# A change to a kernel

A Trainium2 kernel in raw Bass. Each change is traced through the code before it is run; then its result is given, and at the end why.

## The inputs

From the reference program:

~~~python
kernel_name = 'mk_macaron_d2_jaxref_r8_58c84e'
~~~

The reference program's inputs, by name, type and shape:

~~~text
L0_attn_x: float32 [32, 256, 128]
L0_attn_W_qkv: float32 [384, 128]
L0_attn_b_qkv: float32 [384]
L0_ffn_router_w: float32 [128, 8]
L0_ffn_w1: float32 [8, 128, 512]
L0_ffn_b1: float32 [8, 512]
L0_ffn_w2: float32 [8, 512, 128]
L0_ffn_b2: float32 [8, 128]
L0_ffn_gamma: float32 [8, 128]
L0_ffn_beta: float32 [8, 128]
L1_attn_w_q: float32 [128, 1024]
L1_attn_w_k: float32 [128, 1024]
L1_attn_w_v: float32 [128, 1024]
L1_attn_w_o: float32 [1024, 128]
L1_attn_rel_bias_table: float32 [32, 16]
L1_ffn_w_gate: float32 [352, 128]
L1_ffn_w_up: float32 [352, 128]
L1_ffn_w_down: float32 [128, 352]
~~~

## The kernel

This version passes the check below. Parts that the changes do not touch are left out, as marked.

~~~python
from contextlib import ExitStack
import numpy as np
import concourse.bass as bass
import concourse.mybir as mybir
F32 = mybir.dt.float32
F16 = mybir.dt.float16
I32 = mybir.dt.int32
U32 = mybir.dt.uint32
ALU = mybir.AluOpType
ACT = mybir.ActivationFunctionType
AX = mybir.AxisListType
P = 128
D = 128
SEQ = 256
BATCH = 32
TOKENS = BATCH * SEQ
TILES = TOKENS // P
GT = 4
GROUPS = TILES // GT
GN = GT * P
SEQ_TILES = SEQ // P
GROUP_SEQS = GN // SEQ
# ... lines 23 to 25 left out
class Memory:
    def __init__(self, nc, stack, prefix, clears=True):
        self.nc, self.stack, self.prefix = nc, stack, prefix
# ... lines 29 to 38 left out
    def sb(self, name, shape, dtype=F32):
        return self.stack.enter_context(self.nc.sbuf_tensor(self.prefix + name, shape, dtype))
    def ps(self, name, shape, dtype=F32):
        return self.stack.enter_context(self.nc.psum_tensor(self.prefix + name, shape, dtype))
    def sem(self, name):
        self.sems.append(self.stack.enter_context(self.nc.semaphore(self.prefix + name)))
        return self.sems[-1]
class Chain:
    def __init__(self, eng, sem):
        self.eng, self.sem, self.n = eng, sem, 0
# ... lines 49 to 51 left out
    def link(self, ins):
        self.n += 1
        ins.then_inc(self.sem, 1)
        self.eng.wait_ge(self.sem, self.n)
# ... lines 56 to 62 left out
def rsqrt(v, chain, y, var, t):
    rsqrt_guess(v, chain, y, var, t)
    for _ in range(NEWTON_STEPS):
        newton_step(v, chain, y, var, t)
class LayerNorm:
    def __init__(self, mem, rows, eps):
        self.rows, self.eps = rows, eps
        self.stats = mem.sb("ln_stats", [P, rows, 6])
        self.mv = mem.sb("ln_mean_var", [P, rows, 2])
        self.var = mem.sb("ln_var", [P, rows])
        self.tmp = mem.sb("ln_tmp", [P, rows])
        self.rstd = mem.sb("ln_rstd", [P, rows])
    PARTS = 2 + NEWTON_STEPS
    def statistics(self, v, chain, x, first_part=0):
# ... lines 77 to 95 left out
    def normalise(self, v, z, x):
        for r in range(self.rows):
            ins = v.tensor_scalar(z(r), x(r), self.mv[:, r, 0:1], self.rstd[:, r:r + 1], ALU.subtract, ALU.mult)
        return ins
def loop_groups(eng, first, last, body):
    if last > first:
        with eng.Fori(first, last) as i:
            body(i)
def there(i, n):
    return not isinstance(i, int) or 0 <= i + n < GROUPS
# ... lines 106 to 111 left out
def decay_attention(nc, name, x_res, ident, wqkv_dram, bqk_dram, bv_dram, decay_dram, combine):
    with ExitStack() as stack:
# ... lines 114 to 124 left out
        ln = LayerNorm(m, GT, 1e-5)
# ... lines 126 to 133 left out
        o_ps = m.ps("o_ps", [P, GT, D])
        loaded = m.sem("loaded")
        link = m.sem("link")
        stats_ready, z_ready = m.sem("stats_ready"), m.sem("z_ready")
        z_turned = m.sem("z_turned")
# ... lines 139 to 143 left out
        o_free = m.sem("o_free")
# ... lines 145 to 187 left out
        def _(act):
            def normalise(i):
                act.wait_ge(stats_ready, i + 1)
                if there(i, -1):
                    act.wait_ge(z_turned, i)
                for r in range(GT):
                    ins = act.activation(z[:, r:r + 1, :], x_res[:, bass.ds(i * GT + r, 1), :], ACT.Identity,
                                         bias=shift[:, r:r + 1], scale=ln.rstd[:, r:r + 1])
                ins.then_inc(z_ready, 1)
# ... lines 197 to 223 left out
        def _(pe):
            def turn(i):
                pe.wait_ge(z_ready, i + 1)
                if there(i, -1):
                    pe.wait_ge(zT_ready, i)
                for r in range(GT):
                    ins = pe.transpose(z_ps[:, r * P:(r + 1) * P], z[:, r, :], ident[:])
                ins.then_inc(z_turned, 1)
# ... lines 232 to 270 left out
EXPERTS = 8
D_FF = 512
CHUNKS = D_FF // P
TOP_K = 2
EXPERT_Z_SCALE = 2.0 ** 8
W1_SCALE = 2.0 ** 6
BLOCK_TILES = 2
BLOCK_ROWS = BLOCK_TILES * P
REGION = TOKENS + BLOCK_ROWS
ROW = D + 1
STEP = 8
STEPS = TILES // STEP
SET = 2
SET_TILES = SET * BLOCK_TILES
SETS = -(-(TOKENS * TOP_K // BLOCK_ROWS + EXPERTS - 1) // (2 * SET)) * 2
BLOCKS = SETS * SET
EMPTY_BLOCKS = BLOCKS - TOKENS * TOP_K // BLOCK_ROWS
EMPTY_START = EXPERTS * REGION
# ... lines 289 to 294 stand in the diff
def moe(nc, name, x_res, ident, a, dram_rows, dram_results, routes, top):
    with ExitStack() as stack:
        m = Memory(nc, stack, name)
        w = {key: m.sb(key, shape, dtype) for key, shape, dtype in (
            ("w1_high", [P, EXPERTS, CHUNKS, P], F16),
# ... lines 300 to 306 stand in the diff
        scattered, returned = ([top.sem(f"{name}{key}{b}") for b in range(2)] for key in ("scattered", "returned"))
        route_tokens(nc, name + "r_", x_res, ident, a, w, dram_rows, scattered)
        run_experts(nc, name + "e_", ident, w, dram_rows, dram_results, returned)
        return Combine(x_res, routes, dram_results)
def route_tokens(nc, name, x_res, ident, a, w, dram_rows, scattered):
    with ExitStack() as stack:
        m = Memory(nc, stack, name)
# ... lines 314 to 319 left out
        before = m.sb("before", [P, P], F16)
# ... lines 321 to 340 left out
        ln = LayerNorm(m, STEP, 1e-5)
# ... lines 342 to 351 left out
        t_ps = [m.ps(f"t_ps{b}", [P, GN]) for b in range(2)]
# ... lines 353 to 355 left out
        loaded, link = m.sem("loaded"), m.sem("link")
        stats_ready, z_ready, z_turned, zT_ready = m.sem("stats_ready"), m.sem("z_ready"), m.sem("z_turned"), m.sem("zT_ready")
# ... lines 358 to 360 left out
        carried = m.sem("carried")
        before_ready, z_doubled = m.sem("before_ready"), m.sem("z_doubled")
        weights_loaded = m.sem("weights_loaded")
        block = stack.enter_context(nc.Block())
        FIRST_LOADS = 16 * 6
        def step_pairs(eng, pair, behind_first=None):
# ... lines 367 to 369 left out
            loop_groups(eng, 1, STEPS // 2 - 1, pair)
            pair(STEPS // 2 - 1)
        def behind(j, s, n):
            return not isinstance(j, int) or 0 <= 2 * j + s + n < STEPS
        @block.sync
        def _(sp):
            sp.dma_start(router[:], a["router"]).then_inc(loaded, 16)
            sp.dma_start(expert_ids[:], a["expert_ids"].partition_broadcast(P)).then_inc(loaded, 16)
            sp.dma_start(region_start[:], a["region_start"].partition_broadcast(P)).then_inc(loaded, 16)
            sp.dma_start(before_f32[:], a["before"]).then_inc(loaded, 16)
            sp.dma_start(block_ids[:], a["block_ids"]).then_inc(loaded, 16)
            sp.dma_start(slots_f32[:], a["slots"]).then_inc(loaded, 16)
# ... lines 382 to 389 stand in the diff
                sp.dma_start(dram_rows[bass.ds(at, BLOCK_ROWS), :].rearrange("(t p) d -> p t d", p=P),
                             zeros[:, e * BLOCK_TILES:(e + 1) * BLOCK_TILES, :]).then_inc(padded, 16)
            sp.dma_start(dram_rows[EMPTY_START:EMPTY_START + EMPTY_BLOCKS * BLOCK_ROWS, :].rearrange("(t p) d -> p t d", p=P),
                         zeros[:, EXPERTS * BLOCK_TILES:SPARE_TILES, :]).then_inc(padded, 16)
            sp.wait_ge(padded, 16 * (EXPERTS + 1))
        @block.vector
        def _(v):
            chain = Chain(v, link)
            def statistics(i, first):
                ln.statistics_part(v, chain, lambda r: x_res[:, i * STEP + r, :], 0)
                if not first:
                    v.wait_ge(z_ready, i)
                ln.statistics(v, chain, None, first_part=1)
                v.scalar_tensor_tensor(shift[:], ln.mv[:, :, 0], -1.0, ln.rstd[:], ALU.mult, ALU.mult).then_inc(stats_ready, 1)
            def choose(j, s):
                i = j * 2 + s
                tiles = bass.ds(i * STEP, STEP)
# ... lines 407 to 413 left out
                v.tensor_tensor(spread[:, tiles], top[:, :, 1], top[:, :, 0], ALU.subtract).then_inc(spread_ready, 1)
# ... lines 415 to 420 left out
                v.tensor_tensor(both[:], hot[:, tiles, 0, :], hot[:, tiles, 1, :], ALU.add).then_inc(both_ready, 1)
# ... lines 422 to 432 left out
            def pair(j):
                chain.restart()
                for s in range(2):
                    if behind(j, s, 1):
                        statistics(j * 2 + s + 1, False)
                    choose(j, s)
# ... lines 439 to 480 left out
        def _(act):
            def normalise(j, s):
                i = j * 2 + s
                act.wait_ge(stats_ready, i + 1)
                if behind(j, s, -2):
                    act.wait_ge(scattered[s], j * SCATTERS)
                for r in range(STEP):
                    ins = act.activation(z[s][:, r:r + 1, 0, 0:D], x_res[:, bass.ds(i * STEP + r, 1), :], ACT.Identity,
                                         bias=shift[:, r:r + 1], scale=ln.rstd[:, r:r + 1])
                ins.then_inc(z_ready, 1)
            def second_copy(s):
                act.activation(z[s][:, :, 1, 0:D], z[s][:, :, 0, 0:D], ACT.Copy).then_inc(z_doubled, 1)
            def turned(i):
                for half in range(2):
                    act.wait_ge(z_turned, i * 2 + (half + 1))
                    act.activation(zT[:, half * GN:(half + 1) * GN], t_ps[half][:], ACT.Copy).then_inc(zT_ready, 1)
            def pair(j):
                for s in range(2):
                    normalise(j, s)
                    turned(j * 2 + s)
# ... lines 501 to 507 stand in the diff
                    act.activation(w["w1_high"][:, e, :, :], w1[:, e, :, :], ACT.Copy, scale=W1_SCALE).then_inc(w1_ready, 1)
            step_pairs(act, pair, keep_high_w1)
            act.wait_ge(spread_ready, STEPS)
            act.activation(tanh[:], spread[:], ACT.Tanh, scale=0.5).then_inc(tanh_ready, 1)
        @block.tensor
        def _(pe):
            def turn_and_route(j, s):
                i = j * 2 + s
                pe.wait_ge(z_ready, i + 1)
                for half in range(2):
                    for r in range(GT):
                        ins = pe.transpose(t_ps[half][:, r * P:(r + 1) * P], z[s][:, half * GT + r, 0, 0:D], ident[:])
                    ins.then_inc(z_turned, 1)
# ... lines 521 to 534 left out
            def pair(j):
                for s in range(2):
                    turn_and_route(j, s)
                    count_before(j * 2 + s)
# ... lines 539 to 542 left out
        def _(pool):
            def pair(j):
                for s in range(2):
                    pool.wait_ge(target_ready, j * 2 + (s + 1))
                    pool.sem_inc(carried, 1)
                    pool.wait_ge(z_doubled, j * 2 + (s + 1))
                    pool.sem_inc(carried, 1)
                    for r in range(STEP):
                        for k in range(TOP_K):
                            pool.indirect_dma_start(dram_rows, bass.IndirectOffsetOnAxis(ap=target[s][:, r, k:k + 1], axis=0),
                                                    z[s][:, r, k, :], None).then_inc(scattered[s], 16)
            step_pairs(pool, pair)
            pool.wait_ge(scattered[0], STEPS // 2 * SCATTERS)
            pool.wait_ge(scattered[1], STEPS // 2 * SCATTERS)
# ... lines 557 to 566 stand in the diff
        res = [m.sb(f"res{b}", [P, SET_TILES, D]) for b in range(2)]
        scaled = [m.sb(f"scaled{b}", [P, SET_TILES, D]) for b in range(2)]
        result = [m.sb(f"result{b}", [P, SET_TILES, D]) for b in range(2)]
        ln = LayerNorm(m, 2 * SET_TILES, 1e-6)
        t_ps = [m.ps(f"t_ps{b}", [P, BLOCK_ROWS]) for b in range(SET)]
# ... lines 572 to 578 stand in the diff
        carried = m.sem("carried")
        block = stack.enter_context(nc.Block())
# ... lines 581 to 610 stand in the diff
                    sp.dma_start(affine[q][:, b, :, :], w["affine"][:, bass.ds(e, 1), :, :].rearrange("p e a d -> p (e a) d"))\
                        .then_inc(affine_loaded[q], 16)
# ... lines 613 to 645 stand in the diff
                for half in range(HALVES):
                    if not (early(n, 1) and b == 0):
                        pe.wait_ge(h_ready, (n * SET + b) * HALVES + (half + 1 - HALVES))
                    for c in range(half * 2, half * 2 + 2):
                        high = w["w1_high"][:, bass.ds(e, 1), c, :].rearrange("p e f -> p (e f)")
                        low = w["w1_low"][:, bass.ds(e, 1), c, :].rearrange("p e f -> p (e f)")
                        pe.matmul(h_ps[half][:, c % 2, :], high, zT_high[:, b, :], start=True, stop=False)
                        pe.matmul(h_ps[half][:, c % 2, :], high, zT_low[:, b, :], start=False, stop=False)
                        ins = pe.matmul(h_ps[half][:, c % 2, :], low, zT_high[:, b, :], start=False, stop=True)
                    ins.then_inc(h_done, 1)
            def down(n, s, b, e):
                pe.wait_ge(h_ready, (n * SET + b) * HALVES + HALVES)
                if b == 0 and not early(n, 2):
                    pe.wait_ge(o_free, n - 1)
                for t in range(BLOCK_TILES):
                    for c in range(CHUNKS):
                        ins = pe.matmul(o_ps[s][:, b * BLOCK_TILES + t, :], hT[:, b, c, t * P:(t + 1) * P],
                                        w["w2"][:, bass.ds(e, 1), c, :].rearrange("p e d -> p (e d)"),
# ... lines 664 to 689 stand in the diff
                act.wait_ge(z_turned, n * SET + (b + 1))
                if not early(n, 1):
                    act.wait_ge(h_done, (n * SET + (b + 1 - SET)) * HALVES)
                act.activation(zT_high[:, b, :], t_ps[b][:], ACT.Copy, scale=EXPERT_Z_SCALE).then_inc(high_ready, 1)
            def hidden(n, b):
                e = expert(act, n, b)
                for half in range(HALVES):
                    act.wait_ge(h_done, (n * SET + b) * HALVES + (half + 1))
                    for c in range(half * 2, half * 2 + 2):
# ... lines 699 to 711 stand in the diff
                keep_high(0, b)
# ... lines 713 to 719 stand in the diff
            def keep_low(n, b):
# ... lines 721 to 731 stand in the diff
                chain.link(ins)
# ... lines 733 to 751 stand in the diff
                                                 affine[q][:, r // BLOCK_TILES, BETA, :], ALU.mult, ALU.add)
                ins.then_inc(result_ready, 1)
            def ring(j):
                chain.restart()
# ... lines 756 to 796 stand in the diff
                pool.wait_ge(slot_ready, n + 1)
                pool.sem_inc(carried, 1)
                for t in range(SET_TILES):
# ... lines 800 to 815 stand in the diff
    def __init__(self, x_res, routes, dram_results):
        self.x_res, self.gate = x_res, routes["gate"]
        self.results = dram_results[0:TOP_K * TOKENS, :].rearrange("(k t p) d -> p t k d", p=P, k=TOP_K)
    def allocate(self, m, groups):
# ... lines 820 to 823 left out
        self.carried = m.sem("carried")
    def load(self, sp, i, first):
        for r in range(GT):
            if not (isinstance(i, int) and i == 0):
                sp.wait_ge(self.landed[r], i * (16 * TOP_K))
                sp.sem_inc(self.carried, 1)
            if r == 0 and first > 0:
                sp.wait_ge(self.added, i - (first - 1))
                sp.sem_inc(self.carried, 1)
            at = bass.ds((i - first) * GT + r, 1)
            for k in range(TOP_K):
                sp.dma_start(self.got[:, at, k, :], self.results[:, bass.ds(i * GT + r, 1), k, :]).then_inc(self.landed[r], 16)
# ... lines 836 to 839 left out
    def add(self, v, i, first=0):
# ... lines 841 to 850 left out
        v.sem_inc(self.carried, 1)
FP4_BLOCK = 16
INNER = 352
INNER_CHUNKS = [(c, min(P, INNER - c)) for c in range(0, INNER, P)]
CHUNK_COUNT = len(INNER_CHUNKS)
# ... lines 856 to 862 left out
PAIR = 2
class Fp4:
# ... lines 865 to 882 left out
    def scales(self, v, chain, src):
        chain.link(self.peaks(v, src))
        return self.scales_of_peaks(v, chain)
# ... lines 886 to 900 left out
class Fp4Stream:
# ... lines 902 to 917 left out
    def scales(self, v, floor):
        return v.scalar_tensor_tensor(self.scale[:], self.peak, 1.0 / FP4_MAX, floor[:].to_broadcast([P, self.blocks]),
                                      ALU.mult, ALU.max)
    def invert(self, v):
        return v.reciprocal(self.inverse[:], self.raised[:])
    def divide(self, eng, src, part=0, parts=1):
        at, size, blocks = self.width // parts * part, self.width // parts, self.blocks // parts
# ... lines 925 to 927 left out
    def size(self, act, sized, part=0, parts=1):
        at, size = self.width // parts * part, self.width // parts
        return act.activation(sized, self.ratio[:, at:at + size], ACT.Abs, scale=STEP_SCALE)
    def round_up(self, v, sized, part=0, parts=1):
        at, size = self.width // parts * part, self.width // parts
        return v.scalar_tensor_tensor(self.steps[:, at:at + size], sized, ROUND, self.ratio[:, at:at + size], ALU.max, ALU.add)
    def round_back(self, v, sized, part=0, parts=1):
        at, size = self.width // parts * part, self.width // parts
# ... lines 936 to 939 left out
class Fp4Weights:
    HALVES = 2 * CHUNK_COUNT * P
    LOADS = 16 * (2 * CHUNK_COUNT + 1)
    def __init__(self, m, w_up_gate, w_down, ident, a):
        self.w_up_gate, self.w_down, self.ident, self.a = w_up_gate, w_down, ident, a
        self.rows = m.sb("rows", [P, self.HALVES + INNER])
        self.quant = Fp4(m, "w", self.HALVES + INNER)
        self.t_ps = [m.ps(f"w_ps{n}", [P, CHUNK_COUNT * P]) for n in range(3)]
# ... lines 948 to 964 left out
    def turn(self, pe):
        pe.wait_ge(self.quantised, 1)
        for n in range(2):
            for c in range(CHUNK_COUNT):
                col = (n * CHUNK_COUNT + c) * P
                ins = pe.transpose(self.t_ps[n][:, c * P:(c + 1) * P], self.rows[:, col:col + P], self.ident[:])
            ins.then_inc(self.turned, 1)
        for c, (at, size) in enumerate(INNER_CHUNKS):
            ins = pe.transpose(self.t_ps[2][0:size, c * P:(c + 1) * P], self.rows[:, self.HALVES + at:self.HALVES + at + size],
                               self.ident[:])
        ins.then_inc(self.turned, 1)
# ... lines 976 to 979 left out
        for c, (_, size) in enumerate(INNER_CHUNKS):
            act.activation(self.w_down[0:size, c, :], self.t_ps[2][0:size, c * P:(c + 1) * P], ACT.Copy).then_inc(self.kept, 1)
        act.wait_ge(self.kept, 2 + CHUNK_COUNT)
def fp4_ffn(nc, name, x_res, ident, w_up_gate, w_down, ln, raw_there, out_dram):
    with ExitStack() as stack:
# ... lines 985 to 994 left out
        floor = m.sb("floor", [P, 1])
        gate_ps = m.ps("gate_ps", [P, PAIR, 512])
        up_ps = m.ps("up_ps", [P, PAIR, 512])
        t_ps = m.ps("t_ps", [P, GN])
        o_ps = m.ps("o_ps", [P, GT, D])
        size_ps = m.ps("size_ps", [P, PAIR, 512])
        HALVES = GT // PAIR
        HALF_W = PAIR * INNER
        h_sizes = [size_ps[:, r % PAIR, 0:INNER] for r in range(GT)]
        quant_h = Fp4Stream(m, "h", GT * INNER, size_ps[:, 0, INNER:INNER + GT * INNER // FP4_BLOCK])
        quant_z = Fp4Stream(m, "z", GT * D, size_ps[:, 1, INNER:INNER + GT * D // FP4_BLOCK])
        link, pad_ready, stats_ready = m.sem("link"), m.sem("pad_ready"), m.sem("stats_ready")
        z_ready, z_inverted, z_divided, z_sized = m.sem("z_ready"), m.sem("z_inverted"), m.sem("z_divided"), m.sem("z_sized")
        z_rounded, zq_ready, z_turned, zqT_ready = m.sem("z_rounded"), m.sem("zq_ready"), m.sem("z_turned"), m.sem("zqT_ready")
        gate_done, up_done, silu_ready, h_ready = m.sem("gate_done"), m.sem("up_done"), m.sem("silu_ready"), m.sem("h_ready")
        h_inverted, h_divided, h_sized = m.sem("h_inverted"), m.sem("h_divided"), m.sem("h_sized")
        h_rounded, hq_ready = m.sem("h_rounded"), m.sem("hq_ready")
        h_turned, hqT_ready, o_done, o_free = m.sem("h_turned"), m.sem("hqT_ready"), m.sem("o_done"), m.sem("o_free")
        stored, carried = m.sem("stored"), m.sem("carried")
# ... lines 1014 to 1017 left out
        def _(sp):
            def store(i):
                sp.wait_ge(o_free, i + 2)
                sp.sem_inc(carried, 1)
                sp.dma_start(out_dram[:, bass.ds(i * GT, GT), :], x_res[:, bass.ds(i * GT, GT), :]).then_inc(stored, 16)
            if out_dram is not None:
                loop_groups(sp, 0, GROUPS, store)
                sp.wait_ge(stored, 16 * GROUPS)
        @block.vector
        def _(v):
# ... lines 1028 to 1040 left out
            def hidden(i, half):
                v.wait_ge(up_done, i * HALVES + (half + 1))
                v.wait_ge(silu_ready, i * HALVES + (half + 1))
                if there(i, -1):
                    v.wait_ge(h_divided, (i - 1) * HALVES + (half + 1))
                at = half * HALF_W
                v.tensor_tensor(h[:, at:at + HALF_W].rearrange("p (r n) -> p r n", n=INNER), silu[:],
                                up_ps[:, :, 0:INNER], ALU.mult).then_inc(h_ready, 1)
            def h_scales(i):
                v.wait_ge(h_ready, (i + 1) * HALVES)
# ... lines 1051 to 1062 stand in the diff
                    quant_h.round_back(v, h_sizes[r], r, GT).then_inc(h_rounded, 1)
            def add_output(i):
                v.wait_ge(o_done, i + 1)
                xg = x_res[:, bass.ds(i * GT, GT), :]
                v.scalar_tensor_tensor(xg, o_ps[:], 0.5, xg, ALU.mult, ALU.add).then_inc(o_free, 1)
            def body(i):
# ... lines 1069 to 1077 stand in the diff
                    add_output(i - 2)
                if there(i, 2):
                    z_scales(i + 2)
            v.sem_inc(o_free, 1)
            chain.restart()
            chain.link(v.memset(floor[:], FP4_FLOOR))
            if not raw_there:
                ln.raw(v, 0, TILES, x_res)
            chain.link(v.memset(ln.tmp[:], 0.0))
            ln.statistics(v, chain, None, first_part=1)
            v.scalar_tensor_tensor(shift[:], ln.mv[:, :, 0], -1.0, ln.rstd[:], ALU.mult, ALU.mult).then_inc(stats_ready, 1)
            z_scales(0)
            z_round(0)
# ... lines 1091 to 1097 stand in the diff
        def _(pool):
            def z_divide(i):
                pool.wait_ge(z_inverted, i + 1)
# ... lines 1101 to 1103 left out
            def z_rescale(i):
                pool.wait_ge(z_rounded, i + 1)
                if there(i, -1):
                    pool.wait_ge(z_turned, i)
                quant_z.rescale(pool, zq[:]).then_inc(zq_ready, 1)
            def h_divide(i):
                pool.wait_ge(h_inverted, i + 1)
                for half in range(HALVES):
                    quant_h.divide(pool, h[:], half, HALVES).then_inc(h_divided, 1)
            def h_rescale(i):
# ... lines 1114 to 1116 left out
                quant_h.rescale(pool, hq[:, 0:GT * INNER]).then_inc(hq_ready, 1)
# ... lines 1118 to 1132 left out
        def _(act):
            def normalise(i):
                if there(i, -1):
                    act.wait_ge(z_divided, i)
                for r in range(GT):
                    t = bass.ds(i * GT + r, 1)
                    ins = act.activation(z[:, r * D:(r + 1) * D], x_res[:, t, :].rearrange("p t d -> p (t d)"), ACT.Identity,
                                         bias=shift[:, t], scale=ln.rstd[:, t])
                ins.then_inc(z_ready, 1)
            def z_size(i):
# ... lines 1143 to 1145 left out
                quant_z.size(act, z_sizes[:]).then_inc(z_sized, 1)
            def h_size(i, r):
                if r % PAIR == 0:
                    act.wait_ge(h_divided, i * HALVES + (r // PAIR + 1))
                if r == 1 and there(i, 2):
                    act.wait_ge(z_inverted, i + 3)
                if r >= PAIR:
                    act.wait_ge(h_rounded, i * GT + (r - PAIR + 1))
                quant_h.size(act, h_sizes[r], r, GT).then_inc(h_sized, 1)
            def z_turn(i):
                act.wait_ge(z_turned, i + 1)
                if there(i, -1):
                    act.wait_ge(up_done, i * HALVES)
                act.activation(zqT[:], t_ps[:], ACT.Copy).then_inc(zqT_ready, 1)
            def gates(i, half):
                act.wait_ge(gate_done, i * HALVES + (half + 1))
                if there(i, -1) or half > 0:
                    act.wait_ge(h_ready, i * HALVES + half)
                act.activation(silu[:], gate_ps[:, :, 0:INNER], ACT.Silu).then_inc(silu_ready, 1)
            def h_turn(i, r):
                act.wait_ge(h_turned, i * GT + (r + 1))
                act.activation(hqT[r % 2][:], t_ps[:, 0:CHUNK_COUNT * P].rearrange("p (c t) -> p c t", t=P),
                               ACT.Copy).then_inc(hqT_ready, 1)
            def finish(i):
                if not isinstance(i, int) or i >= 2:
                    h_turn(i - 2, 0)
                h_size(i - 1, 1)
            def body(i):
                if there(i, -1):
                    finish(i)
                gates(i, 1)
                if there(i, -2):
# ... lines 1178 to 1186 stand in the diff
                    normalise(i + 2)
                if there(i, -2):
                    h_turn(i - 2, 3)
# ... lines 1190 to 1192 left out
                h_size(i, 0)
            act.preload_act_table_set("silu_and_others")
            act.wait_ge(stats_ready, 1)
            normalise(0)
# ... lines 1197 to 1201 left out
            last = GROUPS - 1
# ... lines 1203 to 1211 left out
        def _(pe):
            def z_turn(i):
# ... lines 1214 to 1220 left out
                ins.then_inc(z_turned, 1)
# ... lines 1222 to 1248 left out
            def down(i, r):
                pe.wait_ge(hqT_ready, i * GT + (r + 1))
                if r == 0:
                    pe.wait_ge(o_free, i + 1)
                for c, (_, size) in enumerate(INNER_CHUNKS):
                    ins = pe.matmul(o_ps[:, r, :], hqT[r % 2][0:size, c, :], w_down[0:size, c, :],
                                    start=(c == 0), stop=(c == CHUNK_COUNT - 1))
                if r == GT - 1:
                    ins.then_inc(o_done, 1)
            def body(i):
                ahead, behind = there(i, 1), there(i, -1)
# ... lines 1260 to 1284 left out
            last = GROUPS - 1
# ... lines 1286 to 1295 left out
QUAD = 4
QUADS = HEADS // QUAD
# ... lines 1298 to 1345 left out
        link = m.sem("link")
# ... lines 1347 to 1379 left out
def bias_attention(nc, name, x_res, ident, bias, norms, a):
    with ExitStack() as stack:
# ... lines 1382 to 1404 left out
        t_ps = [m.ps(f"t_ps{b}", [P, SEQ_TILES, SEQ]) for b in range(2)]
        o_ps = [m.ps(f"o_ps{b}", [P, 2, SEQ]) for b in range(GROUP_SEQS)]
        act_ps = m.ps("act_ps", [P, 512])
        v_ps = m.ps("v_ps", [P, QUAD * D])
        loaded, link = m.sem("loaded"), m.sem("link")
# ... lines 1410 to 1444 left out
        def a_heads(n):
            first = n // 2 * 2 * QUAD + n % 2
# ... lines 1447 to 1459 left out
        def early(i, k, n):
            return isinstance(i, int) and i * GROUP_UNITS + k < n
# ... lines 1462 to 1569 left out
        def _(act):
            def normalise(i):
                for r in range(GT):
                    t = bass.ds(i * GT + r, 1)
                    ins = act.activation(z[:, r:r + 1, :], x_res[:, t, :], ACT.Identity, bias=shift[:, t], scale=norms.rstd[:, t])
                ins.then_inc(z_ready, 1)
# ... lines 1576 to 1601 left out
            def body(i, first, ahead):
                for k in range(GROUP_UNITS):
# ... lines 1604 to 1613 left out
                    slot = v_slot_behind(i, k, first, ahead)
# ... lines 1615 to 1647 left out
            last = GROUPS - 1
# ... lines 1649 to 1651 left out
        def _(pool):
            def normalise(i, k):
                pool.wait_ge(inverse_ready, i * GROUP_UNITS + (k + 1))
                pool.tensor_tensor(prob[k % PROBS][:], prob[k % PROBS][:],
                                   inverse[k % PROBS][:].unsqueeze(2).to_broadcast([P, SEQ_TILES, SEQ]), ALU.mult)\
                    .then_inc(prob_ready, 1)
# ... lines 1658 to 1666 left out
        def _(pe):
# ... lines 1668 to 1715 left out
            def outputs(i, k):
                g, b, hd = quad_of(k), k % UNITS // QUAD, k % QUAD
                first, last = g == 0 and hd == 0, g == QUADS - 1 and hd == QUAD - 1
# ... lines 1719 to 1779 left out
            last = GROUPS - 1
# ... lines 1781 to 1785 left out
def build(nc, a, out):
# ... lines 1787 to 1789 left out
    with ExitStack() as stack:
        m = Memory(nc, stack, "top_", clears=False)
        x_res = m.sb("x_res", [P, TILES, D])
        ident = m.sb("ident", [P, P])
# ... lines 1794 to 1805 left out
        dram_rows, dram_results = sparse_buffers(nc)
# ... lines 1807 to 1823 left out
def shape_constants():
# ... lines 1825 to 1830 left out
    half, exact = BUCKETS // 2, BUCKETS // 4
# ... lines 1832 to 1838 left out
    return {"bucket_of": bucket_of, "ident": np.eye(P, dtype=np.float32), "decay": decay.astype(np.float32),
            "expert_ids": np.arange(EXPERTS, dtype=np.float32),
            "region_start": np.arange(EXPERTS, dtype=np.float32) * REGION,
            "block_ids": np.arange(BLOCKS, dtype=np.float32)[None, :],
            "slots": np.concatenate([token_slots.reshape(P, TILES * TOP_K), spare_slots], axis=1).astype(np.float32),
            "before": np.triu(np.ones((P, P), np.float32), 1)}
def layouts(w):
    def c(a):
        return np.ascontiguousarray(a)
    return {
        "x": c(w["L0_attn_x"].reshape(TOKENS, D)),
        "wqkv": c(w["L0_attn_W_qkv"].T),
        "bqk": c(w["L0_attn_b_qkv"].reshape(3, D)[0:2].T),
        "router": c(w["L0_ffn_router_w"]),
# ... lines 1853 to 1859 stand in the diff
        "bias_table": c(w["L1_attn_rel_bias_table"]),
        "wqT": c(w["L1_attn_w_q"].T.reshape(HEADS // 2, P, D).transpose(1, 0, 2)),
        "wkT": c(w["L1_attn_w_k"].T.reshape(HEADS // 2, P, D).transpose(1, 0, 2)),
# ... lines 1863 to 1878 left out
~~~

## The check

Each version is built for the chip and then run in the instruction-level simulator with its race detector on. The run must end, and the outputs must be finite and agree with the reference within bounds. A version can fail by a data race, a semaphore race, a deadlock, NaN or inf, wrong values, a read of memory that it has not written, or a refusal by the build. The simulator fills memory that was never written with NaN and refuses most reads of bytes that still belong to an earlier tile.

## Change 1, to the kernel above

~~~diff
--- before.py
+++ after.py
@@ -289,6 +289,7 @@
 SPARE_TILES = (EXPERTS + EMPTY_BLOCKS) * BLOCK_TILES
 SCATTERS = 16 * STEP * TOP_K
 RING = 4
+SLOTS = 6
 def sparse_buffers(nc):
     return (nc.dram_tensor("rows_by_expert", (EMPTY_START + EMPTY_BLOCKS * BLOCK_ROWS, ROW), F32, kind="Internal").ap(),
             nc.dram_tensor("results_by_token", (TOP_K * TOKENS + SPARE_TILES * P, D), F32, kind="Internal").ap())
@@ -300,7 +301,8 @@
             ("w1_low", [P, EXPERTS, CHUNKS, P], F16),
             ("w2", [P, EXPERTS, CHUNKS, D], F32),
             ("b1", [P, EXPERTS, CHUNKS], F32),
-            ("affine", [P, EXPERTS, 3, D], F32),
+            ("affine", [P, EXPERTS, 2, D], F32),
+            ("b2", [P, EXPERTS, D], F32),
             ("expert_of", [1, BLOCKS], I32),
             ("row_of", [1, BLOCKS], I32))}
         w.update(routes)
@@ -382,8 +384,9 @@
             sp.dma_start(w1[:], a["w1"]).then_inc(weights_loaded, 16)
             sp.dma_start(w["w2"][:], a["w2"]).then_inc(weights_loaded, 16)
             sp.dma_start(w["b1"][:], a["b1"]).then_inc(weights_loaded, 16)
-            sp.dma_start(w["affine"][:], a["affine"].partition_broadcast(P)).then_inc(weights_loaded, 16)
-            sp.wait_ge(weights_loaded, 16 * 4)
+            for key in ("affine", "b2"):
+                sp.dma_start(w[key][:], a[key].partition_broadcast(P)).then_inc(weights_loaded, 16)
+            sp.wait_ge(weights_loaded, 16 * 5)
             sp.wait_ge(tail_ready, 1)
             for e in range(EXPERTS):
                 at = sp.value_load(tail[0:1, e:e + 1], min_val=0, max_val=EXPERTS * REGION - BLOCK_ROWS)
@@ -501,7 +504,7 @@
                     second_copy(s)
             act.preload_act_table_set("gelu_and_others")
             def keep_high_w1():
-                act.wait_ge(weights_loaded, 16 * 4)
+                act.wait_ge(weights_loaded, 16 * 5)
                 for e in range(EXPERTS):
                     if e > 0:
                         act.wait_ge(w1_ready, 2 * e)
@@ -557,10 +560,11 @@
 def run_experts(nc, name, ident, w, dram_rows, dram_results, returned):
     with ExitStack() as stack:
         m = Memory(nc, stack, name)
-        z = [m.sb(f"z{b}", [P, SET_TILES, ROW]) for b in range(RING)]
-        slot = [m.sb(f"slot{b}", [P, SET_TILES], U32) for b in range(RING)]
-        z_b2 = [m.sb(f"z_b2{b}", [P, SET_TILES, D]) for b in range(RING)]
-        affine = [m.sb(f"affine{b}", [P, SET, 3, D]) for b in range(RING)]
+        z = [m.sb(f"z{b}", [P, SET_TILES, ROW]) for b in range(2)]
+        b2 = [m.sb(f"b2{b}", [P, SET, D]) for b in range(2)]
+        slot = [m.sb(f"slot{b}", [P, SET_TILES], U32) for b in range(SLOTS)]
+        z_b2 = [m.sb(f"z_b2{b}", [P, SET_TILES, D]) for b in range(2)]
+        affine = [m.sb(f"affine{b}", [P, SET, 2, D]) for b in range(RING)]
         zT_high = m.sb("zT_high", [P, SET, BLOCK_ROWS], F16)
         zT_low = m.sb("zT_low", [P, SET, BLOCK_ROWS], F16)
         hT = m.sb("hT", [P, SET, CHUNKS, BLOCK_ROWS])
@@ -572,7 +576,8 @@
         h_ps = [m.ps(f"h_ps{b}", [P, 2, BLOCK_ROWS]) for b in range(CHUNKS // 2)]
         o_ps = [m.ps(f"o_ps{b}", [P, SET_TILES, D]) for b in range(2)]
         link, z_turned, high_ready, low_ready = m.sem("link"), m.sem("z_turned"), m.sem("high_ready"), m.sem("low_ready")
-        z_loaded = [m.sem(f"z_loaded{b}") for b in range(RING)]
+        z_loaded = [m.sem(f"z_loaded{b}") for b in range(2)]
+        b2_loaded = [m.sem(f"b2_loaded{b}") for b in range(2)]
         affine_loaded = [m.sem(f"affine_loaded{b}") for b in range(RING)]
         h_done, h_ready, o_done, o_free = m.sem("h_done"), m.sem("h_ready"), m.sem("o_done"), m.sem("o_free")
         slot_ready, zb_ready, result_ready = m.sem("slot_ready"), m.sem("zb_ready"), m.sem("result_ready")
@@ -581,30 +586,33 @@
         HALVES = CHUNKS // 2
         SET_LOADS = 16 * SET
         SET_RETURNS = 16 * SET_TILES
-        GAMMA, BETA, B2 = range(3)
-        def set_rings(eng, ring, unrolled=1):
-            for j in range(unrolled):
-                ring(j)
-            loop_groups(eng, unrolled, SETS // RING - 1, ring)
-            ring(SETS // RING - 1)
-        def behind(j, q, n):
-            return not isinstance(j, int) or 0 <= RING * j + q + n < SETS
+        GAMMA, BETA = range(2)
+        def set_rings(eng, size, ring):
+            ring(0)
+            loop_groups(eng, 1, SETS // size - 1, ring)
+            ring(SETS // size - 1)
+        def behind(j, q, n, size=RING):
+            return not isinstance(j, int) or 0 <= size * j + q + n < SETS
         def early(n, first):
             return isinstance(n, int) and n < first
         def expert(eng, n, b):
             return eng.value_load(w["expert_of"][0:1, bass.ds(n * SET + b, 1)], min_val=0, max_val=EXPERTS - 1)
-        def nth_in_ring(j, q, n):
-            return j + (q + n) // RING, (q + n) % RING
+        def nth_of_two(j, q, n, size):
+            return j * (size // 2) + (q + n) // 2, (q + n) % 2
         def tiles(b):
             return slice(b * BLOCK_TILES, (b + 1) * BLOCK_TILES)
         @block.sync
         def _(sp):
-            def load_rows(n, q):
+            def load_rows(n, s):
                 for b in range(SET):
                     at = sp.value_load(w["row_of"][0:1, bass.ds(n * SET + b, 1)], min_val=0,
                                        max_val=EMPTY_START + EMPTY_BLOCKS * BLOCK_ROWS - BLOCK_ROWS)
-                    sp.dma_start(z[q][:, tiles(b), :], dram_rows[bass.ds(at, BLOCK_ROWS), :].rearrange("(t p) d -> p t d", p=P))\
-                        .then_inc(z_loaded[q], 16)
+                    sp.dma_start(z[s][:, tiles(b), :], dram_rows[bass.ds(at, BLOCK_ROWS), :].rearrange("(t p) d -> p t d", p=P))\
+                        .then_inc(z_loaded[s], 16)
+            def load_b2(n, s):
+                for b in range(SET):
+                    e = expert(sp, n, b)
+                    sp.dma_start(b2[s][:, b, :], w["b2"][:, bass.ds(e, 1), :].rearrange("p e d -> p (e d)")).then_inc(b2_loaded[s], 16)
             def load_affine(n, q):
                 for b in range(SET):
                     e = expert(sp, n, b)
@@ -613,33 +621,35 @@
             def ring(j):
                 for q in range(RING):
                     n = j * RING + q
-                    if behind(j, q, 3):
-                        if not early(n, 1):
-                            sp.wait_ge(z_turned, n * SET)
+                    if behind(j, q, 2):
+                        sp.wait_ge(z_turned, n * SET + SET)
+                        sp.sem_inc(carried, 1)
+                        sp.wait_ge(slot_ready, n + 1)
+                        sp.sem_inc(carried, 1)
+                        load_rows(n + 2, q % 2)
+                        sp.wait_ge(zb_ready, n + 1)
+                        sp.sem_inc(carried, 1)
+                        load_b2(n + 2, q % 2)
+                    if behind(j, q, 1):
+                        if not early(n, 3):
+                            sp.wait_ge(result_ready, n - 2)
                             sp.sem_inc(carried, 1)
-                            sp.wait_ge(zb_ready, n)
-                            sp.sem_inc(carried, 1)
-                        load_rows(n + 3, (q + 3) % RING)
-                    if behind(j, q, 2):
-                        if not early(n, 2):
-                            sp.wait_ge(result_ready, n - 1)
-                            sp.sem_inc(carried, 1)
-                        load_affine(n + 2, (q + 2) % RING)
-            load_rows(0, 0)
-            load_rows(1, 1)
+                        load_affine(n + 1, (q + 1) % RING)
+            for n in range(2):
+                load_rows(n, n)
+            for n in range(2):
+                load_b2(n, n)
             load_affine(0, 0)
-            load_rows(2, 2)
-            load_affine(1, 1)
-            set_rings(sp, ring)
+            set_rings(sp, RING, ring)
         @block.tensor
         def _(pe):
-            def turn(n, b, nth, q):
+            def turn(n, b, nth, s):
                 if b == 0:
-                    pe.wait_ge(z_loaded[q], nth * SET_LOADS + SET_LOADS)
+                    pe.wait_ge(z_loaded[s], nth * SET_LOADS + SET_LOADS)
                 if not early(n, 1):
                     pe.wait_ge(low_ready, n * SET + (b + 1 - SET))
                 for t in range(BLOCK_TILES):
-                    ins = pe.transpose(t_ps[b][:, t * P:(t + 1) * P], z[q][:, b * BLOCK_TILES + t, 0:D], ident[:])
+                    ins = pe.transpose(t_ps[b][:, t * P:(t + 1) * P], z[s][:, b * BLOCK_TILES + t, 0:D], ident[:])
                 ins.then_inc(z_turned, 1)
             def up(n, b, e):
                 pe.wait_ge(low_ready, n * SET + (b + 1))
@@ -664,26 +674,26 @@
                                         start=(c == 0), stop=(c == CHUNKS - 1))
                 if b == SET - 1:
                     ins.then_inc(o_done, 1)
-            def ring(j):
-                now = [expert(pe, j * RING, b) for b in range(SET)]
-                for q in range(RING):
-                    n = j * RING + q
+            def pair(j):
+                now = [expert(pe, j * 2, b) for b in range(SET)]
+                for q in range(2):
+                    n = j * 2 + q
                     following = []
                     for b in range(SET):
-                        if behind(j, q, 1):
+                        if q == 0:
                             following.append(expert(pe, n + 1, b))
-                        down(n, q % 2, b, now[b])
-                        if behind(j, q, 1):
-                            up(n + 1, b, following[b])
-                        if behind(j, q, 2):
-                            turn(n + 2, b, *nth_in_ring(j, q, 2))
+                        down(n, q, b, now[b])
+                        if behind(j, q, 1, 2):
+                            up(n + 1, b, following[b] if q == 0 else expert(pe, n + 1, b))
+                        if behind(j, q, 2, 2):
+                            turn(n + 2, b, *nth_of_two(j, q, 2, 2))
                     now = following
             for b in range(SET):
                 turn(0, b, 0, 0)
             for b in range(SET):
                 up(0, b, expert(pe, 0, b))
                 turn(1, b, 0, 1)
-            set_rings(pe, ring)
+            set_rings(pe, 2, pair)
         @block.scalar
         def _(act):
             def keep_high(n, b):
@@ -699,13 +709,13 @@
                         ins = act.activation(hT[:, b, c, :], h_ps[half][:, c % 2, :], ACT.Gelu, scale=1.0 / (EXPERT_Z_SCALE * W1_SCALE),
                                              bias=w["b1"][:, bass.ds(e, 1), c])
                     ins.then_inc(h_ready, 1)
-            def ring(j):
-                for q in range(RING):
-                    n = j * RING + q
+            def pair(j):
+                for q in range(2):
+                    n = j * 2 + q
                     for b in range(SET):
-                        if behind(j, q, 1):
+                        if behind(j, q, 1, 2):
                             hidden(n + 1, b)
-                        if behind(j, q, 2):
+                        if behind(j, q, 2, 2):
                             keep_high(n + 2, b)
             act.preload_act_table_set("gelu_and_others")
             for b in range(SET):
@@ -713,7 +723,7 @@
             for b in range(SET):
                 hidden(0, b)
                 keep_high(1, b)
-            set_rings(act, ring)
+            set_rings(act, 2, pair)
         @block.vector
         def _(v):
             chain = Chain(v, link)
@@ -721,11 +731,10 @@
                 v.wait_ge(high_ready, n * SET + (b + 1))
                 v.scalar_tensor_tensor(zT_low[:, b, :], t_ps[b][:], EXPERT_Z_SCALE, zT_high[:, b, :], ALU.mult, ALU.subtract)\
                     .then_inc(low_ready, 1)
-            def residual(n, q):
-                s = q % 2
+            def residual(n, s):
                 v.wait_ge(o_done, n + 1)
                 v.wait_ge(zb_ready, n + 1)
-                v.tensor_tensor(res[s][:], o_ps[s][:], z_b2[q][:], ALU.add).then_inc(o_free, 1)
+                v.tensor_tensor(res[s][:], o_ps[s][:], z_b2[s][:], ALU.add).then_inc(o_free, 1)
                 v.wait_ge(o_free, n + 1)
                 for r in range(SET_TILES):
                     ins = v.bn_stats(ln.stats[:, s * SET_TILES + r, :], res[s][:, r, :])
@@ -733,19 +742,20 @@
                 for r in range(SET_TILES):
                     ins = v.bn_aggr(ln.mv[:, s * SET_TILES + r, :], ln.stats[:, s * SET_TILES + r, :])
                 chain.link(ins)
-            def roots_of_pair():
-                chain.link(v.tensor_scalar(ln.var[:], ln.mv[:, :, 1], ln.eps, None, ALU.add))
-                rsqrt(v, chain, ln.rstd[:], ln.var[:], ln.tmp[:])
-            def normalise(n, nth, q):
-                s = q % 2
-                v.wait_ge(affine_loaded[q], nth * SET_LOADS + SET_LOADS)
+            def roots(first, last):
+                at = slice(first * SET_TILES, last * SET_TILES)
+                chain.link(v.tensor_scalar(ln.var[:, at], ln.mv[:, at, 1], ln.eps, None, ALU.add))
+                rsqrt(v, chain, ln.rstd[:, at], ln.var[:, at], ln.tmp[:, at])
+            def normalise(n, j, q):
+                s, nth = q % 2, j * (RING // 2) + q // 2
+                v.wait_ge(affine_loaded[q], j * SET_LOADS + SET_LOADS)
                 for r in range(SET_TILES):
                     at = s * SET_TILES + r
                     ins = v.scalar_tensor_tensor(scaled[s][:, r, :], res[s][:, r, :], ln.mv[:, at, 0:1],
                                                  affine[q][:, r // BLOCK_TILES, GAMMA, :], ALU.subtract, ALU.mult)
                 chain.link(ins)
                 if not early(n, 2):
-                    v.wait_ge(returned[s], (nth * (RING // 2) + q // 2) * SET_RETURNS)
+                    v.wait_ge(returned[s], nth * SET_RETURNS)
                 for r in range(SET_TILES):
                     at = s * SET_TILES + r
                     ins = v.scalar_tensor_tensor(result[s][:, r, :], scaled[s][:, r, :], ln.rstd[:, at:at + 1],
@@ -756,41 +766,43 @@
                 for q in range(RING):
                     n = j * RING + q
                     if behind(j, q, -1):
-                        residual(n - 1, (q - 1) % RING)
+                        residual(n - 1, (q - 1) % 2)
                     if behind(j, q, 2):
                         keep_low(n + 2, 0)
                     if behind(j, q, -2):
                         if q % 2 == 0:
-                            roots_of_pair()
-                        normalise(n - 2, *nth_in_ring(j, q, -2))
+                            roots(0, 2)
+                        normalise(n - 2, j + (q - 2) // RING, (q - 2) % RING)
                     if behind(j, q, 2):
                         keep_low(n + 2, 1)
             for n in range(2):
                 for b in range(SET):
                     keep_low(n, b)
-            set_rings(v, ring)
-            residual(SETS - 1, RING - 1)
-            roots_of_pair()
-            normalise(SETS - 2, SETS // RING - 1, RING - 2)
-            normalise(SETS - 1, SETS // RING - 1, RING - 1)
+            set_rings(v, RING, ring)
+            last = SETS // RING - 1
+            roots(0, 1)
+            normalise(SETS - 2, last, RING - 2)
+            residual(SETS - 1, 1)
+            roots(1, 2)
+            normalise(SETS - 1, last, RING - 1)
         @block.gpsimd
         def _(pool):
-            def take(n, nth, q):
-                pool.wait_ge(z_loaded[q], nth * SET_LOADS + SET_LOADS)
+            def take(n, nth, s, q):
+                pool.wait_ge(z_loaded[s], nth * SET_LOADS + SET_LOADS)
                 pool.sem_inc(carried, 1)
-                if not early(n, RING):
-                    pool.wait_ge(returned[q % 2], (nth * (RING // 2) + q // 2 - 1) * SET_RETURNS)
+                if not early(n, SLOTS):
+                    pool.wait_ge(returned[s], (nth - (SLOTS // 2 - 1)) * SET_RETURNS)
                     pool.sem_inc(carried, 1)
-                pool.tensor_copy(slot[q][:], z[q][:, :, D:ROW].bitcast(U32).rearrange("p t o -> p (t o)")).then_inc(slot_ready, 1)
-                pool.wait_ge(affine_loaded[q], nth * SET_LOADS + SET_LOADS)
+                pool.tensor_copy(slot[q][:], z[s][:, :, D:ROW].bitcast(U32).rearrange("p t o -> p (t o)")).then_inc(slot_ready, 1)
+                pool.wait_ge(b2_loaded[s], nth * SET_LOADS + SET_LOADS)
                 pool.sem_inc(carried, 1)
-                if not early(n, RING):
-                    pool.wait_ge(o_free, n - (RING - 1))
+                if not early(n, 2):
+                    pool.wait_ge(o_free, n - 1)
                     pool.sem_inc(carried, 1)
                 shape = [P, SET, BLOCK_TILES, D]
-                pool.tensor_tensor(z_b2[q][:].rearrange("p (b t) d -> p b t d", b=SET),
-                                   z[q][:, :, 0:D].rearrange("p (b t) d -> p b t d", b=SET),
-                                   affine[q][:, :, B2, :].unsqueeze(2).to_broadcast(shape), ALU.add).then_inc(zb_ready, 1)
+                pool.tensor_tensor(z_b2[s][:].rearrange("p (b t) d -> p b t d", b=SET),
+                                   z[s][:, :, 0:D].rearrange("p (b t) d -> p b t d", b=SET),
+                                   b2[s][:].unsqueeze(2).to_broadcast(shape), ALU.add).then_inc(zb_ready, 1)
             def give_back(n, q):
                 pool.wait_ge(result_ready, n + 1)
                 pool.sem_inc(carried, 1)
@@ -800,16 +812,16 @@
                     pool.indirect_dma_start(dram_results, bass.IndirectOffsetOnAxis(ap=slot[q][:, t:t + 1], axis=0),
                                             result[q % 2][:, t, :], None).then_inc(returned[q % 2], 16)
             def ring(j):
-                for q in range(RING):
-                    n = j * RING + q
-                    if behind(j, q, -2):
-                        give_back(n - 2, (q - 2) % RING)
-                    if behind(j, q, 1):
-                        take(n + 1, *nth_in_ring(j, q, 1))
-            take(0, 0, 0)
-            set_rings(pool, ring)
-            give_back(SETS - 2, RING - 2)
-            give_back(SETS - 1, RING - 1)
+                for q in range(SLOTS):
+                    n = j * SLOTS + q
+                    if behind(j, q, 1, SLOTS):
+                        take(n + 1, *nth_of_two(j, q, 1, SLOTS), (q + 1) % SLOTS)
+                    if behind(j, q, -2, SLOTS):
+                        give_back(n - 2, (q - 2) % SLOTS)
+            take(0, 0, 0, 0)
+            set_rings(pool, SLOTS, ring)
+            give_back(SETS - 2, SLOTS - 2)
+            give_back(SETS - 1, SLOTS - 1)
             for s in range(2):
                 pool.wait_ge(returned[s], SETS // 2 * SET_RETURNS)
 class Combine:
@@ -1051,12 +1063,13 @@
                 chain.link(quant_h.peaks(v, h[:]))
                 chain.link(quant_h.raised_scales(v, floor))
                 quant_h.invert(v).then_inc(h_inverted, 1)
-            def h_round(i):
-                v.wait_ge(h_sized, i * GT + 1)
-                if there(i, -1):
-                    v.wait_ge(hq_ready, i)
-                quant_h.scales(v, floor)
-                for r in range(GT):
+            def h_round(i, half):
+                if half == 0:
+                    v.wait_ge(h_sized, i * GT + 1)
+                    if there(i, -1):
+                        v.wait_ge(hq_ready, i)
+                    quant_h.scales(v, floor)
+                for r in range(half * PAIR, half * PAIR + PAIR):
                     if r > 0:
                         v.wait_ge(h_sized, i * GT + (r + 1))
                     chain.link(quant_h.round_up(v, h_sizes[r], r, GT))
@@ -1069,9 +1082,11 @@
                 chain.restart()
                 hidden(i, 0)
                 if there(i, -1):
-                    h_round(i - 1)
+                    h_round(i - 1, 0)
                 if there(i, 1):
                     z_round(i + 1)
+                if there(i, -1):
+                    h_round(i - 1, 1)
                 hidden(i, 1)
                 h_scales(i)
                 if there(i, -2):
@@ -1091,7 +1106,8 @@
             z_scales(1)
             groups_in_order(v, body)
             chain.restart()
-            h_round(GROUPS - 1)
+            for half in range(HALVES):
+                h_round(GROUPS - 1, half)
             add_output(GROUPS - 2)
             add_output(GROUPS - 1)
         @block.gpsimd
@@ -1178,9 +1194,10 @@
                     h_turn(i - 2, 1)
                 if there(i, -1):
                     h_size(i - 1, 2)
-                    h_size(i - 1, 3)
                 if there(i, 1):
                     z_size(i + 1)
+                if there(i, -1):
+                    h_size(i - 1, 3)
                 if there(i, -2):
                     h_turn(i - 2, 2)
                 if there(i, 2):
@@ -1853,7 +1870,8 @@
         "w1": c(w["L0_ffn_w1"].reshape(EXPERTS, D, CHUNKS, P).transpose(1, 0, 2, 3)),
         "b1": c(w["L0_ffn_b1"].reshape(EXPERTS, CHUNKS, P).transpose(2, 0, 1)),
         "w2": c(w["L0_ffn_w2"].reshape(EXPERTS, CHUNKS, P, D).transpose(2, 0, 1, 3)),
-        "affine": c(np.stack([w["L0_ffn_gamma"], w["L0_ffn_beta"], w["L0_ffn_b2"]], axis=1)),
+        "affine": c(np.stack([w["L0_ffn_gamma"], w["L0_ffn_beta"]], axis=1)),
+        "b2": c(w["L0_ffn_b2"]),
         "w_gate": c(w["L1_ffn_w_gate"]),
         "w_up": c(w["L1_ffn_w_up"]),
         "w_down": c(w["L1_ffn_w_down"]),
~~~

### Trace

1. Hunks in order.
- Adds `SLOTS = 6`.
- `w["affine"]` becomes `[P, 8, 2, D]`, and a new `w["b2"]` is `[P, 8, D]`. There is one more load, so `weights_loaded` targets become 80 in SP and ACT.
- `run_experts`: `z`, `b2` and `z_b2` have two buffers each, `slot` has six, and `affine` has four of `[P, 2, 2, D]`. `z_loaded` has two semaphores and a new `b2_loaded` has two.
- `set_rings`, `behind` and `nth_of_two` take a size.
- SP gets new waits and load order, plus `load_b2`.
- PE and ACT loop by pairs. DVE splits the roots and reworks its tail. Pool loops by six, and `take` runs before `give_back`.
- `fp4_ffn`: `h_round` splits in halves around `z_round`, and ACT moves `z_size` before `h_size(i - 1, 3)`.
- The host layout splits `b2` from `affine`.

2. Trip counts. `TOKENS * TOP_K // BLOCK_ROWS` = 64, plus 7 is 71, and the ceiling of 71/4 is 18, so SETS = 36. Ring sizes 2, 4 and 6 give 18, 9 and 6 trips, all exact. In register loops `behind` is always true. Largest look-ahead: size 2, j = 16, q = 1, n + 2 = 35. Size 4, j = 7: n + 2 = 33. Size 6, j = 4: n + 1 = 30. All are below 36.

3. New weights. `w["b2"]` is loaded from `a["b2"]`, `[8, 128]`, broadcast to P. Five loads give 80, and both waits say `16 * 5`. The layout's `affine` has shape `[8, 2, 128]`, which matches the tile.

4. Space in `run_experts`. Two fewer `z` save 4128 bytes per partition, two fewer `z_b2` save 4096, and a smaller `affine` saves 4096. The new `b2` costs 2048 and the extra `slot` tiles 32. The total shrinks.

5. PE experts. At q = 0, `following` holds the experts of n + 1 and becomes `now` for q = 1. At q = 1 `up` loads its own expert, and `now` becomes empty, then `pair` reloads it. On trip 17, q = 1, `up` is skipped and `down(35, 1, ...)` uses values taken at q = 0. This is consistent.

6. `z_loaded` counts. `nth_of_two(j, q, 2, 2)` gives (j + 1, q) for set 2j + 2 + q. Set 2 waits for 64 on `z_loaded[0]`, and two sets of 32 reach it. Set 35 waits for 18 * 32 = 576. SP issues set 2 only after `z_turned` and `slot_ready` show that PE and Pool passed their waits for 32, so increments of different sets do not mix.

7. Does the reuse of `z[s]` wait for every reader? It now has two buffers, and SP at n = 0 runs `sp.wait_ge(z_turned, n * SET + SET)` (2), `sp.wait_ge(slot_ready, n + 1)` (1), then `load_rows(n + 2, q % 2)`, which writes all of `z[0]`. Only after that comes `sp.wait_ge(zb_ready, n + 1)`, which guards `load_b2`. The readers of `z[0]` for set 0 are three:
 - PE's transposes, covered by `z_turned` at 2.
 - Pool's `tensor_copy(slot[q][:], z[s][:, :, D:ROW]...)`, covered by `slot_ready`.
 - Pool's `tensor_tensor(z_b2[s]..., z[s][:, :, 0:D]..., b2[s]...)`, which signals `zb_ready`.

8. Can another chain cover the third reader? In `take(0, 0, 0, 0)` it follows the slot copy that increments `slot_ready`, and additionally waits `pool.wait_ge(b2_loaded[s], ...)` for 32. Those b2 DMAs are issued after both initial row loads. `z_turned` at 2 comes from `turn(0, 0)` and `turn(0, 1)`, which wait for `z_loaded[0]` alone. Neither path contains the add. The wait for `zb_ready` stands after the DMA on SP, so it cannot hold it back. The load of set 2 into `z[0]` is unordered with the add of set 0.

9. Does steady state close it? For n = 10, SP needs `z_turned` at 22 and `slot_ready` at 11 before loading set 12 into `z[0]`. The add of set 10 waits `o_free` at 9, that is `residual(8)`, which follows `down(8)`. `turn(10, 1)` is issued right after `down(8, 1)` and `up(9, 1)`. PE's own `o_free` wait in `down(8)` is for 7. Nothing shows that the add of set 10 has completed. The removed code had `sp.wait_ge(zb_ready, n)` before `load_rows(n + 3, ...)`, where set n - 1 owned the buffer. That wait now comes too late for rows. The Trainium skill's SBUF page states that DMA and engines use separate ports, so no port arbitration orders the two either.

10. Other buffers. `b2[s]` is reloaded after `zb_ready` at n + 1, which is ordered. The add into `z_b2[s]` waits `o_free` at n - 1, so `residual(n - 2)` has read it. `affine` for n + 1 replaces set n - 3, and `result_ready` at n - 2 covers that. A slot for set m replaces m - 6; the target (m // 2 - 2) * 64 equals the returns through m - 6. These close.

11. Could a deadlock come first? SP at n waits for the add of n, which needs `residual(n - 2)` in DVE trip n - 1. That needs `down(n - 2)` and rows already loaded. Pool's `take(n + 1)` needs `o_free` at n, from `residual(n - 1)`, at the head of DVE trip n. `give_back(n - 2)` follows, well before `normalise(n)` in DVE trip n + 2. No cycle is found.

12. DVE tail. `residual(34, 0)` runs in trip 35, `roots(0, 1)` serves set 34, then `residual(35, 1)` and `roots(1, 2)` serve set 35. In the loop `roots(0, 2)` at even n covers n - 2 and n - 1, both aggregated. `affine_loaded` gets the right j, since `(q - 2) // RING` is -1 for q below 2.

13. `fp4_ffn`. ACT's `h_size(i - 1, 3)` writes `size_ps` bank 1 and now follows `z_size(i + 1)`, so it can run beside `z_round(i + 1)` on DVE. `quant_z` was given `size_ps[:, 1, INNER:...]`, the same bank. The bodies of `z_round` and of the `Fp4Stream` constructor are left out. If `z_round` calls `quant_z.scales`, which reads `self.peak`, this would be a second unordered bank access; the point stays open. The semaphore order itself does not block: `h_size` 2 needs `h_rounded` for r = 0, `h_size` 3 that for r = 1, both from half 0.

14. Weighing. The missing order in steps 7 to 9 exists from set 0 on every schedule and is met in the first MoE, ahead of `fp4_ffn`. The race detector should report the row DMA into `z[0]` against Pool's add reading it. Wrong values could follow from the same cause but would be seen later. A data race is forecast.

Verdict before the run: it fails with a data race (chance of passing: 4 in 100).

### Result

The version failed with a data race.

~~~text
RaceCondition: Single-core race (core 0)
WRITE(p0_e_z0) without proper synchronization with prior op READ(p0_e_z0) which is Pool instruction #135, but this WRITE is only synchronized with Pool instructions through #133. The current op is SDMA packets on HWDGE queue of SP (qSPDynamicHW) engines 0,1,2,3,4,5,6,7,8,9,10,11,12,13,14,15 (#32 on engine 0).
Prior Instruction I-5712 :  PL TensorTensor out=[dt.float32@p0_e_z_b20_set:[[512, 128], [1, 512]]] in=[dt.float32@p0_e_z0_set:[[516, 128], [129, 4], [1, 128]], dt.float32@p0_e_b20_set:[[256, 128], [128, 2], [0, 2], [1, 128]]] op=AluOpType.add  update:S[p0_e_zb_ready]++1
Current Instruction I-2202 :  SP DMACopy out=[dt.float32@p0_e_z0_set:[[516, 128], [129, 2], [1, 129]], R64[SP_bcreg0_lo:SP_bcreg0_hi]] in=[dt.float32@rows_by_expert_set:R[SP_tmp_2200][[129, 128], [16512, 2], [1, 129]], R64[SP_bcreg0_lo:SP_bcreg0_hi]] queue=qSPDynamicHW mode=Copy oob_is_err=True cce_op=AluOpType.bypass single_packet=False ant_dge_precooked=True  update:S[p0_e_z_loaded0]+=16
~~~

## Trying a fix

Step 7 found this fault. Pool #135 is the `TensorTensor` that reads `p0_e_z0` and increments `zb_ready`. The current op, SP's row DMA into `z0`, is synchronized only through Pool #133. The `zb_ready` wait must stand before `load_rows`.

~~~diff
--- before.py
+++ after.py
@@ -627,7 +627,7 @@
                         sp.wait_ge(slot_ready, n + 1)
                         sp.sem_inc(carried, 1)
-                        load_rows(n + 2, q % 2)
                         sp.wait_ge(zb_ready, n + 1)
                         sp.sem_inc(carried, 1)
+                        load_rows(n + 2, q % 2)
                         load_b2(n + 2, q % 2)
                     if behind(j, q, 1):
~~~

`zb_ready` at n + 1 now orders both loads behind the add of set n. That add needs `b2` from SP trip n - 2 and `residual(n - 2)`, neither of which needs the rows of n + 2, so no cycle arises. Counts and space stay. The main risk is a second fault in `fp4_ffn`: `h_size(i - 1, 3)` now follows `z_size(i + 1)` and may meet `quant_z` peak reads in the same PSUM bank; the deciding lines are left out. Chance of passing: 77 in 100.

The patched version passed the check.

The pass confirms that the fault is gone and that no deadlock or second fault shows in the simulator; the patched version was not run on a chip. The patch cures the fault. It gives up the overlap of the row load for set n + 2 with Pool's add of set n. The `slot_ready` wait is kept but is now redundant, since the add follows the slot copy on Pool. The bank conflict feared in `fp4_ffn`, a guess at left-out lines, was not reported.

## Why change 1 failed

A refill has to wait for the last read of the old rows. Before the change, SP's `zb_ready` wait at n stood ahead of `load_rows(n + 3, ...)`.

A chip would be exposed too (not run). The add can still wait for `o_free` when the DMA lands, and the Trainium skill's SBUF page gives DMA and engines separate ports. Rows of set n + 2 would enter set n's residual.

The trace in hindsight. The forecast was right, and by the true cause. Step 7 decided it, and steps 8 and 9 ruled out an indirect order, at set 0 and at set 10. Step 13 left a doubt on the PSUM bank shared by `quant_z` and `h_size(i - 1, 3)`, because the bodies of `z_round` and the `Fp4Stream` constructor are left out. The patched version keeps that order, and the check reported no race in it; what `z_round` reads stays unseen. The pass likewise supports step 11's finding of no cycle, since the patch makes SP wait earlier for the add.

To carry over. When a ring of buffers is made shorter, or the refill's wait is moved, list every reader of the old contents and check that each one's completion is ordered before the refilling DMA, here by a direct wait or through a chain of waits, not merely before the next one. An earlier read by the same engine does not cover its later read.
